# A change to a kernel

A Trainium2 kernel in raw Bass. Each change is traced through the code before it is run; then its result is given, and at the end why.

## The inputs

From the reference program:

~~~python
kernel_name = 'mk_adaln_d1_jaxref_r4_0fc955'
~~~

The reference program's inputs, by name, type and shape:

~~~text
L0_attn_x: float32 [2, 2048, 256]
L0_attn_ln_w: float32 [256]
L0_attn_ln_b: float32 [256]
L0_attn_f_W_in: float32 [1024, 256]
L0_attn_f_W_conv: float32 [512, 4]
L0_attn_f_b_conv: float32 [512]
L0_attn_f_W_x: float32 [48, 512]
L0_attn_f_W_dt: float32 [512, 16]
L0_attn_f_b_dt: float32 [512]
L0_attn_f_A_log: float32 [512, 16]
L0_attn_f_D: float32 [512]
L0_attn_f_W_out: float32 [256, 512]
L0_attn_b_W_in: float32 [1024, 256]
L0_attn_b_W_conv: float32 [512, 4]
L0_attn_b_b_conv: float32 [512]
L0_attn_b_W_x: float32 [48, 512]
L0_attn_b_W_dt: float32 [512, 16]
L0_attn_b_b_dt: float32 [512]
L0_attn_b_A_log: float32 [512, 16]
L0_attn_b_D: float32 [512]
L0_attn_b_W_out: float32 [256, 512]
L0_ffn_gate_w: float32 [8, 256]
L0_ffn_w1: float32 [8, 256, 256]
L0_ffn_b1: float32 [8, 256]
L0_ffn_w2: float32 [8, 256, 256]
L0_ffn_b2: float32 [8, 256]
L0_ffn_w3: float32 [8, 256, 256]
L0_ffn_b3: float32 [8, 256]
L0_ffn_sw1: float32 [512, 256]
L0_ffn_sw2: float32 [512, 256]
L0_ffn_sw3: float32 [256, 512]
L0_c: float32 [2, 256]
L0_wmod: float32 [256, 1536]
~~~

## The kernel

This version passes the check below. Parts that the changes do not touch are left out, as marked.

~~~python
from contextlib import ExitStack
import concourse.bass as bass
from concourse import mybir
ALU = mybir.AluOpType
ACT = mybir.ActivationFunctionType
AX_X = mybir.AxisListType.X
F32 = mybir.dt.float32
U32 = mybir.dt.uint32
I32 = mybir.dt.int32
P = 128
BATCH, SEQ, DM = 2, 2048, 256
DI = 2 * DM
# ... lines 13 to 16 left out
TB = 512
NBLK = BATCH * SEQ // TB
# ... lines 19 to 21 left out
NC = DI // P
GN = 4
NG = DS // GN
CH = P // GN
UNITS = NC * GN
STEPS = 2 * NBLK
ALL_UNITS = STEPS * UNITS
# ... lines 29 to 42 left out
ORDER = [0, 3, 1, 2, 4, 7, 5, 6]
X_LOADS = [0, 1, 2, 2, 3, 3, 3, 3]
LAST = NBLK - 1
ROUTE = 8
S_G, S_U, S_O = (3, 5), (4, 6), (7, 4)
F_CONST = 15
TAKEN = [n for n in range(NBLK) if n not in (SEG, NBLK - 1)] + [NBLK - 1, SEG]
XP_AT = [(15, 0), (15, 2), (3, 0), (3, 2)]
CONV_AT = [(2, 1), (2, 2), (5, 1), (6, 0)]
OUT_AT = [(4, 1), (5, 0)]
# ... lines 53 to 74 stand in the diff
BANK_USE = bank_uses()
MOD_ORDER = [(0, 0), (1, 0), (0, 1), (0, 2), (1, 1), (1, 2)]
# ... lines 77 to 87 stand in the diff
    return sum(keeps_state(u) for u in range(U + 1))
def mixer_and_experts(nc, A, out):
    with ExitStack() as top:
        sem = lambda name: top.enter_context(nc.semaphore(name))
        dram = lambda name, shape: nc.dram_tensor(name, shape, F32, kind="Internal").ap()
        xnT_dram = dram("xnT_scratch", (NBLK, P, KD * TB))
        t_dram = dram("t_scratch", (NBLK, P, NT * DM))
        bc_dram = dram("bc_scratch", (2, 2, 1, NG, GN, TB))
        dt_dram = dram("dt_scratch", (2, NC, GN, CH, TB))
        dtu_dram = dram("dtu_scratch", (2, CH, TB))
# ... lines 98 to 101 left out
        psum = top.enter_context(nc.psum_tensor("psum", [P, 8, TB], F32))
# ... lines 103 to 105 left out
        keep = lambda name, shape, dt=F32: top.enter_context(nc.sbuf_tensor(name, shape, dt))
        ident = keep("ident", [P, P])
        mix = ExitStack()
        sb2 = lambda name, shape, dt=F32: mix.enter_context(nc.sbuf_tensor(name, shape, dt))
# ... lines 110 to 121 left out
        neg_a = sb2("neg_a", [P, 2, UNITS, NG])
# ... lines 123 to 130 left out
        state = sb2("state", [P, 2, UNITS, NG, 1])
        sp_tmp = sb2("sp_tmp", [P, NC, TB])
        t_blk = sp_tmp[:, 0:2, :].rearrange("p a b -> p (a b)")
        x_dbl = sp_tmp[0:48, NC - 1, :]
        dt = sb2("dt", [P, NC, TB])
        dtu = dt
        with_decays = nc.sbuf_base
        dt_rep = sb2("dt_rep", [P, 2, GN, TB])
        dtu_rep = sb2("dtu_rep", [P, 1, TB])
# ... lines 140 to 170 left out
        before = sb3("before", [P, P])
# ... lines 172 to 240 left out
        part = lambda at, n, m: flat[:, at * DM:(at + n * m) * DM].rearrange("p (n d) -> p n d", n=n)
        hx = part(0, 4, 2)
        yt = part(8, 4, 1)
        xtT = part(12, 2, 1)
        hs = part(14, 2, 1)
        hsT = part(16, 2, 1)
        xt = flat[:, 18 * DM:18 * DM + 4 * ROW].rearrange("p (n d) -> p n d", n=4)
        row_gate = part(24, 2, 1)
# ... lines 249 to 279 left out
        xnT_full = sem("xnT_full")
        xnT_copied = sem("xnT_copied")
        xnT_stored = [sem("xnT_stored0"), sem("xnT_stored1")]
        xnT_loaded = [sem("xnT_loaded0"), sem("xnT_loaded1")]
        taps_loaded = [sem("taps_loaded0"), sem("taps_loaded1")]
        bank_full = [sem("bank_full0"), sem("bank_full1")]
        bank_free = [sem("bank_free0"), sem("bank_free1")]
        xp_ready = sem("xp_ready")
        bc_stored = sem("bc_stored")
        b_loaded = sem("b_loaded")
        c_loaded = sem("c_loaded")
        dt_stored = sem("dt_stored")
        dt_loaded = [sem("dt_loaded0"), sem("dt_loaded1")]
# ... lines 293 to 299 stand in the diff
        dtu_loaded = sem("dtu_loaded")
        xc_done = sem("xc_done")
        sz_done = sem("sz_done")
        pool_mult_done = sem("pool_mult_done")
        vector_mult_done = sem("vector_mult_done")
        exp_done = sem("exp_done")
        scan_done = sem("scan_done")
        prod_done = sem("prod_done")
# ... lines 308 to 376 left out
        def take_bank(pe, kind, q, index):
            n = BANK_USE[kind, q, index]
            if n >= 2:
                pe.wait_ge(bank_free[n % 2], n // 2)
            return PS_P + n % 2, bank_full[n % 2]
        def filled(eng, kind, q, index):
            n = BANK_USE[kind, q, index]
            eng.wait_ge(bank_full[n % 2], n // 2 + 1)
            return PS_P + n % 2, bank_free[n % 2]
        def drained(eng, kind, q, index):
            n = BANK_USE[kind, q, index]
            eng.wait_ge(bank_free[n % 2], n // 2 + 1)
        def turn_bank(n, kd):
            return PS_Y if n == LAST else 2 * ((n - 1) % 2) + kd
        def mult_ready(eng, U):
            if on_pool(U):
                eng.wait_ge(pool_mult_done, pool_mults(U))
# ... lines 394 to 398 left out
        def b_ready(eng, U):
            eng.wait_ge(b_loaded, 16 * GN * (U // UNITS + 1))
# ... lines 401 to 413 left out
        def _(sp):
# ... lines 415 to 439 left out
            def load_xnT(q):
# ... lines 441 to 443 left out
                filled(sp, "z", q - 2, 3)
                sp.dma_start(xnT[:, q % 2].rearrange("p k t -> p (k t)"), xnT_dram[block_of(q)]
                             ).then_inc(xnT_loaded[q % 2], 16)
            def load_taps(q, c):
                if NC * q + c >= 2:
                    filled(sp, "conv", *divmod(NC * q + c - 2, NC))
                sp.dma_start(taps[:, c % 2].rearrange("p t m -> p (t m)"), taps_dram[NC * (q % 2) + c]
                             ).then_inc(taps_loaded[c % 2], 16)
            def spread_rows(q):
                drained(sp, "xdbl", q, 0)
                if q >= 2:
                    sp.wait_ge(b_loaded, 16 * GN * (q - 1))
                    sp.wait_ge(c_loaded, 16 * GN * (q - 1))
# ... lines 457 to 460 left out
                if q >= 2:
                    last = UNITS * (q - 1) - 1
                    mult_ready(sp, last)
                    mult_ready(sp, last - 1)
                    sp.wait_ge(prod_done, last + 1)
                for wide, is_c, loaded in ((b_rep, 0, b_loaded), (c_rep, 1, c_loaded)):
                    for a in range(GN):
                        sp.dma_start(wide[q % 2][a * CH:(a + 1) * CH, :, :],
# ... lines 469 to 475 stand in the diff
            def spread_dt(q, c):
                G = NC * q + c
                sp.wait_ge(dt_stored, 16 * (G + 1))
                if G >= 2:
                    sp.wait_ge(exp_done, NG * GN * (G - 1))
# ... lines 481 to 503 stand in the diff
                    drained(sp, "out", q, b)
                sp.dma_start(t_dram[block_of(q)], t_blk).then_inc(t_stored, 16)
            for k in range(6):
                load_taps(*divmod(k, NC))
            spread_rows(0)
            store_dt(0, 0)
# ... lines 510 to 531 stand in the diff
                spread_dt(q, 3)
                if q + 2 < STEPS:
# ... lines 534 to 545 stand in the diff
            sp.wait_ge(prod_done, UNITS * (STEPS - 1))
            sp.wait_ge(chunk_summed, NC * (STEPS - 1))
            sp.wait_ge(mod_stored, 16)
            for dst, name in ((gate, "gate"), (fmod, None)):
                sp.dma_start(dst[:], mod_dram if name is None else A[name]).then_inc(f_gate_loaded, 16)
            def load_block(p):
                n = TAKEN[p]
                if p >= 2:
# ... lines 554 to 569 left out
            store_sum(STEPS - 1)
            sp.wait_ge(t_stored, 16 * STEPS)
# ... lines 572 to 612 left out
        def _(pool):
            nc.gpsimd.memset(ident[:], 0.0).then_inc(consts, 1)
# ... lines 615 to 617 left out
            nc.gpsimd.affine_select(out=ident[:], in_=ident[:], compare_op=ALU.not_equal, fill=1.0,
                                    base=0, pattern=[[-1, P]], channel_multiplier=1).then_inc(consts, 1)
            nc.gpsimd.memset(no_halo[:], 0.0).then_inc(zeroed, 1)
            for n, away in enumerate(range(-P + CH, P, CH)):
# ... lines 622 to 624 left out
            def power(n, ln):
                part = slice(ORDER[n] * NT, (ORDER[n] + 1) * NT)
                pool.wait_ge(p1_var, 2 * n + ln + 1)
                nc.gpsimd.tensor_tensor(rstd[:, ln, part], rstd[:, ln, part], minus_half[:], ALU.pow
# ... lines 629 to 632 left out
            for D in range(2):
                if D == 1:
                    power(0, 0)
                for c in range(NC):
                    nc.gpsimd.tensor_tensor(
                        taps_out[:, NC * D + c], ident[:].rearrange("p (a m) -> p a m", a=1).broadcast_to((P, TAPS, P)),
                        w_conv[:, D, c, :].rearrange("p (t a) -> p t a", a=1).broadcast_to((P, TAPS, P)),
                        ALU.mult).then_inc(taps_built, 1)
            power(0, 1)
# ... lines 642 to 651 stand in the diff
            def multiply(U):
                n = pool_mults(U)
                pool.wait_ge(dtu_loaded, 16 * GN * n)
                b_ready(pool, U)
                dbu_free(pool, U)
                nc.gpsimd.tensor_tensor(dbu[:, U % DBU, :, :], dtu_rep[:].broadcast_to((P, NG, TB)),
                                        b_rep[U // UNITS % 2][:], ALU.mult).then_inc(pool_mult_done, 1)
            def weigh(U):
                q = U // UNITS
                if U % UNITS == 0:
                    pool.wait_ge(c_loaded, 16 * GN * (q + 1))
# ... lines 663 to 694 left out
                    pool.wait_ge(f_count, 5)
                    nc.gpsimd.tensor_copy(tile_no[:], count_i[:]).then_inc(f_const, 1)
                    nc.gpsimd.tensor_copy(token_no[:], token_i[:]).then_inc(f_const, 1)
                    nc.gpsimd.tensor_copy(landed[:], landed_i[:].rearrange("p a b -> p (a b)")).then_inc(f_const, 1)
                if t == 9:
                    nc.gpsimd.tensor_copy(trash_no[:], trash_i[:]).then_inc(f_const, 1)
                    nc.gpsimd.tensor_copy(region[:], region_i[:]).then_inc(f_const, 1)
                    nc.gpsimd.tensor_copy(carry[:], region_i[:]).then_inc(f_const, 1)
# ... lines 703 to 737 stand in the diff
            for p in range(2):
                norm_power(p)
            def scatter(p, k):
                n, m = TAKEN[p], 2 * p + k
                pool.wait_ge(a_slots, m + 1)
                pool.wait_ge(scaled, (NT + 2) * (m + 1))
                for tt in range(NT):
                    nc.gpsimd.indirect_dma_start(
# ... lines 746 to 761 left out
            def tiles(s, r):
# ... lines 763 to 773 left out
                nc.gpsimd.indirect_dma_start(
                    out, bass.IndirectOffsetOnAxis(ap=target_u[:, r:r + 1], axis=0), yt[:, r % 4, :], None,
                    compute_op=ALU.add).then_inc(y_stored[r % 4], 16)
            tile_loop(pool, tiles)
        @block.scalar
        def _(act):
# ... lines 780 to 787 left out
            for b, j, parts in ((0, 0, (0, 1)), (1, 0, (0, 1)), (0, 1, (None,)), (0, 2, (1, 0)), (1, 1, (None,)),
                                (1, 2, (1, 0))):
                act.wait_ge(mod_full, mod_order(b, j) + 1)
                for n, add in enumerate(parts):
# ... lines 792 to 794 left out
                    if add:
                        nc.scalar.activation(out_, in_, ACT.Identity, bias=1.0).then_inc(mod_copied, 1)
                    else:
                        nc.scalar.activation(out_, in_, ACT.Copy).then_inc(mod_copied, 1)
# ... lines 799 to 801 left out
            for D in range(2):
                for c in range(NC):
                    nc.scalar.activation(diag_d[:, D, c, :], ident[:], ACT.Copy, scale=d_skip[:, D, c:c + 1]
                                         ).then_inc(diag_done, 1)
            act.wait_ge(neg_a_done, 1)
            nc.scalar.activation(neg_a[:], neg_a[:], ACT.Copy, scale=-1.0).then_inc(neg_a_done, 1)
            act.wait_ge(ln_loaded, 32)
            def copy_turned(n, kd):
                act.wait_ge(xnT_full, KD * n + kd + 1)
                if n == 0:
                    bank, free = filled(act, "turn", 0, kd)
                else:
                    bank, free = turn_bank(n, kd), None
# ... lines 815 to 817 left out
                nc.scalar.activation(dst, psum[:, bank, :], ACT.Identity, scale=ln_w[:, kd:kd + 1],
                                     bias=ln_b[:, kd:kd + 1]).then_inc(xnT_copied, 1)
                if n == 0:
                    act.wait_ge(xnT_copied, kd + 1)
                    act.sem_inc(free, 1)
# ... lines 823 to 834 left out
            def copy_xp(q, c):
                k = NC * q + c
                D = q % 2
                before, body, after = ((slice(0, HALO), slice(HALO, HALO + TB), slice(TB - HALO, TB)) if D == 0 else
                                       (slice(TB, TB + HALO), slice(0, TB), slice(0, HALO)))
                if k >= 2:
                    filled(act, "conv", *divmod(k - 2, NC))
                if q // 2 % SEG == 0:
                    nc.scalar.activation(xp[:, c % 2, before], no_halo[:], ACT.Copy).then_inc(xp_ready, 1)
                else:
                    act.wait_ge(xp_ready, 3 * (k - 2 * NC + 1))
                    nc.scalar.activation(xp[:, c % 2, before], halo[:, D, c, :], ACT.Copy).then_inc(xp_ready, 1)
                bank, free = filled(act, "x", q, c)
                nc.scalar.activation(xp[:, c % 2, body], psum[:, bank, :], ACT.Copy).then_inc(xp_ready, 1)
                act.wait_ge(xp_ready, 3 * k + 2)
                nc.scalar.activation(halo[:, D, c, :], xp[:, c % 2, body][:, after], ACT.Copy).then_inc(xp_ready, 1)
                act.sem_inc(free, 1)
            def copy_z(q, c):
                if c == 0 and q > 0:
                    filled(act, "out", q - 1, 1)
# ... lines 855 to 857 left out
                bank, free = filled(act, "z", q, c)
                nc.scalar.activation(sz[:, c, :], psum[:, bank, :], ACT.Copy).then_inc(free, 1)
            def copy_out(q, b):
                bank, free = filled(act, "out", q, b)
                nc.scalar.activation(t_blk[:, b * TB:(b + 1) * TB], psum[:, bank, :], ACT.Copy).then_inc(free, 1)
            def silu_z(q):
                for c in (NC - 2, NC - 1):
                    drained(act, "z", q, c)
                nc.scalar.activation(sz[:], sz[:], ACT.Silu).then_inc(sz_done, 1)
                nc.scalar.preload_act_table_set(EXP_AND_LN)
            def copy_conv(q, c):
                if c == 0 and q >= 2:
                    act.wait_ge(chunk_summed, NC * (q - 1))
                bank, free = filled(act, "conv", q, c)
                nc.scalar.activation(xc[:, q % 2, c, :], psum[:, bank, :], ACT.Identity,
                                     bias=b_conv[:, q % 2, c:c + 1]).then_inc(free, 1)
            def silu_xc(q):
                for c in (NC - 2, NC - 1):
                    drained(act, "conv", q, c)
# ... lines 877 to 889 stand in the diff
                    act.wait_ge(bc_stored, 16 * (q + 1))
                bank, free = filled(act, "dt", q, c)
                nc.scalar.activation(dt[:, c, :], psum[:, bank, :], ACT.Relu,
                                     bias=b_dt[:, q % 2, c:c + 1]).then_inc(sp_relu, 1)
                nc.scalar.activation(sp_tmp[:, c, :], psum[:, bank, :], ACT.Abs,
# ... lines 895 to 905 stand in the diff
                act.wait_ge(scan_done, NG * (U + 1))
                nc.scalar.activation(state[:, q % 2, u, :, :], hst[:, U % RING, :, last:last + 1], ACT.Copy
                                     ).then_inc(state_saved, 1)
            def decay(U, i):
                q, u = divmod(U, UNITS)
                G, j = divmod(U, GN)
                K = NG * U + i
                if j == 0 and i == 0:
                    act.wait_ge(dt_loaded[G % 2], 16 * GN * (G // 2 + 1))
                if K >= 4:
                    act.wait_ge(scan_done, K - 3)
                nc.scalar.activation(psum[:, PS_A + i, :], dt_rep[:, G % 2, j, :], ACT.Exp,
# ... lines 918 to 924 left out
            copy_block(1)
            for c in range(2, NC):
                copy_xp(0, c)
            copy_block(2)
            for c in range(2, NC):
                copy_conv(0, c)
            silu_xc(0)
# ... lines 932 to 941 stand in the diff
            copy_block(5)
            act.wait_ge(w_late, 32)
            nc.scalar.activation(w_out[:], w_out[:], ACT.Copy, scale=0.5).then_inc(w_out_done, 1)
            copy_block(6)
            act.wait_ge(neg_a_done, 2)
            for T in range(ALL_UNITS):
                q, t = divmod(T, UNITS)
                ahead = q + 1 < STEPS
                for n in range(NG):
                    if n == 3 and T > 0 and keeps_state(T - 1):
                        save_state(T - 1)
                    decay(T, n)
                    if T == 0 and n == 3:
                        copy_block(LAST)
                    if q > 0 and (t, n) in OUT_AT:
                        copy_out(q - 1, OUT_AT.index((t, n)))
                    if (t, n) in Z_AT:
                        copy_z(q, Z_AT.index((t, n)))
                    if (t, n) == SILU_Z_AT:
                        silu_z(q)
                    if ahead:
                        if (t, n) in CONV_AT:
                            copy_conv(q + 1, CONV_AT.index((t, n)))
                        if (t, n) == SILU_X_AT:
                            silu_xc(q + 1)
                        if (t, n) in XP_AT[2:]:
                            copy_xp(q + 1, XP_AT.index((t, n)))
                        if (t, n) == XDBL_AT:
# ... lines 970 to 977 stand in the diff
            act.wait_ge(pool_mult_done, pool_mults(ALL_UNITS - 1))
            act.wait_ge(f_const, F_CONST)
            nc.scalar.activation(send[:].rearrange("p m t d -> p (m t d)"),
                                 no_halo[:, 0:1].broadcast_to((P, 4 * NT * ROW)), ACT.Copy).then_inc(trash_set, 1)
            act.wait_ge(trash_set, 1)
            nc.scalar.activation(trash[:, :, DM], trash_no[:], ACT.Copy).then_inc(trash_set, 1)
            def turned(n):
                if n >= 2:
                    act.wait_ge(s_u_full, NC * (n - 1))
                for kd in range(KD):
                    act.wait_ge(t_full[kd], n + 1)
                    nc.scalar.activation(h2T[:, n % 2, kd, :], psum[:, kd, :], ACT.Copy).then_inc(t_free[kd], 1)
# ... lines 990 to 998 left out
            def scale_tokens(p, k):
# ... lines 1000 to 1005 left out
                for tt in range(NT):
                    t = n * NT + tt
                    nc.scalar.activation(send[:, m % 4, tt, 0:DM], h2[:, t, :], ACT.Copy, scale=weight[:, k, t:t + 1]
                                         ).then_inc(scaled, 1)
                nc.scalar.activation(send[:, m % 4, :, DM], token_no[:, rows_of(n)], ACT.Copy).then_inc(scaled, 1)
                nc.scalar.activation(send[:, m % 4, :, DM + 1:ROW],
                                     batch_flag[:, n // SEG:n // SEG + 1, :].broadcast_to((P, NT, BATCH)), ACT.Copy
                                     ).then_inc(scaled, 1)
            copy_out(STEPS - 1, 0)
            for n in range(NBLK):
                turned(n)
                if n == 0:
                    copy_out(STEPS - 1, 1)
# ... lines 1019 to 1030 left out
            def copy_tile(s, r):
# ... lines 1032 to 1034 left out
                nc.scalar.activation(xtT[:, r % 2, :], psum[:, r % 2, 0:DM], ACT.Copy).then_inc(xtT_copied, 1)
# ... lines 1036 to 1040 left out
            def begin_gate(s, r, m):
# ... lines 1042 to 1044 left out
                nc.scalar.activation(row_gate[:, r % 2, :], fmod[:, 0, 3, :], ACT.Copy, scale=xt[:, r % 4, DM + 1:DM + 2]
                                     ).then_inc(gate_begun, 1)
            def copy_hidden(s, r):
# ... lines 1048 to 1050 left out
                nc.scalar.activation(hsT[:, r % 2, :], psum[:, 4 + r % 2, 0:DM], ACT.Copy).then_inc(hsT_copied, 1)
# ... lines 1052 to 1067 left out
        def _(dve):
            def statistics(ln, n):
# ... lines 1070 to 1081 left out
                part = slice(k * NT, (k + 1) * NT)
                nc.vector.tensor_scalar(rstd[:, ln, part], mv[:, ln, part, 1], EPS, None, ALU.add).then_inc(p1_var, 1)
            def modulate(n):
# ... lines 1085 to 1092 left out
                for tt in range(NT):
                    tile = H[:, k * NT + tt, :]
                    dve.wait_ge(p1_scaled, NT * n + tt + 1)
                    nc.vector.scalar_tensor_tensor(tile, tile, rstd[:, 0, k * NT + tt:k * NT + tt + 1], mod[:, b, 0, :],
                                                   ALU.mult, ALU.add).then_inc(h_done, 1)
# ... lines 1098 to 1106 left out
            def bound_gates():
                dve.wait_ge(mod_copied, 10)
                for n, j in enumerate((2, 5)):
# ... lines 1110 to 1116 left out
                    nc.vector.scalar_tensor_tensor(mod[:, :, j, :], mod_sign[:], -1.0, mod_abs[:], ALU.add, ALU.mult
# ... lines 1118 to 1132 left out
            def multiply(U):
# ... lines 1134 to 1136 left out
                nc.vector.tensor_tensor(dbu[:, U % DBU, :, :],
                                        psum[:, PS_U:PS_U + 1, :].broadcast_to((P, NG, TB)),
                                        b_rep[U // UNITS % 2][:], ALU.mult).then_inc(vector_mult_done, 1)
            def scan(U, i):
                q, u = divmod(U, UNITS)
                backward = q % 2 == 1
                if i == 0:
                    mult_ready(dve, U)
                    if U >= RING:
                        dve.wait_ge(chunk_summed, (U - RING) // GN + 1)
                start = 0.0 if q // 2 % SEG == 0 else state[:, q % 2, u, i, :]
                dve.wait_ge(exp_done, NG * U + i + 1)
                nc.vector.tensor_tensor_scan(
                    time_order(hst[:, U % RING, i, :], backward), time_order(psum[:, PS_A + i, :], backward),
                    time_order(dbu[:, U % DBU, i, :], backward), start, ALU.mult, ALU.add).then_inc(scan_done, 1)
            def row(n, j, count):
                return fmod[:, n // SEG, j:j + 1, :].broadcast_to((P, count, DM))
            def norm_statistics(p):
# ... lines 1155 to 1160 left out
                nc.vector.tensor_tensor(block_x1, block_x1, tin[:, half], ALU.add).then_inc(f_x1, 1)
# ... lines 1162 to 1168 left out
                nc.vector.tensor_scalar(fvar[:, half], fmv[:, half, :, 1], EPS, None, ALU.add).then_inc(f_var, 1)
            def norm_apply(p):
# ... lines 1171 to 1176 left out
                for tt in range(NT):
                    t = n * NT + tt
                    dve.wait_ge(f_norm, NT * p + tt + 1)
                    nc.vector.scalar_tensor_tensor(h2[:, t, :], h2[:, t, :], frstd[:, half, tt:tt + 1],
                                                   fmod[:, n // SEG, 1, :], ALU.mult, ALU.add).then_inc(f_h2, 1)
# ... lines 1182 to 1190 left out
            def rank_experts(p):
# ... lines 1192 to 1199 left out
                chain(nc.vector.tensor_reduce(fsum[:], sc, axis=AX_X, op=ALU.add))
# ... lines 1201 to 1210 left out
                chain(nc.vector.tensor_tensor(cmp_gt[:], cmp_gt[:], cmp_eq[:], ALU.add))
                chain(nc.vector.tensor_reduce(rank[:, rows_of(n), :], cmp_gt[:], axis=AX_X, op=ALU.add))
# ... lines 1213 to 1220 left out
            def place_tokens(p):
# ... lines 1222 to 1224 left out
                counted(nc.vector.tensor_tensor(
                    place[:], psum[:, 2, NT * NE:2 * NT * NE].rearrange("p (t e) -> p t e", t=NT),
                    carry[:].rearrange("p (a e) -> p a e", a=1).broadcast_to((P, NT, NE)), ALU.add))
                settle()
                nc.vector.tensor_tensor(carry[:], carry[:], psum[:, 2, 2 * NT * NE:2 * NT * NE + NE], ALU.add
# ... lines 1230 to 1237 left out
                for k in range(2):
                    nc.vector.tensor_reduce(weight[:, k, rows], picked_w[:, k], axis=AX_X, op=ALU.add
                                            ).then_inc(a_weights, 1)
                for k in range(2):
                    counted(nc.vector.tensor_reduce(slot[:, k, rows], picked[:, k], axis=AX_X, op=ALU.add))
# ... lines 1243 to 1252 left out
            def add_shared(j):
                for b in range(2):
# ... lines 1255 to 1263 left out
                    nc.vector.tensor_tensor(half_x1, half_x1, o_tmp[:], ALU.add).then_inc(s_x1, 1)
# ... lines 1265 to 1267 left out
            for T in range(ALL_UNITS):
                q, t = divmod(T, UNITS)
                if T + 1 < ALL_UNITS and not on_pool(T + 1):
                    multiply(T + 1)
                if T == 2:
# ... lines 1273 to 1275 left out
                for i in range(NG):
                    scan(T, i)
# ... lines 1278 to 1287 left out
            dve.wait_ge(scan_done, NG * ALL_UNITS)
            h = hst[:, (ALL_UNITS - 1) % RING, :, :]
            nc.vector.tensor_tensor(h, h, c_rep[(STEPS - 1) % 2][:], ALU.mult).then_inc(prod_done, 1)
# ... lines 1291 to 1294 left out
            gate_y(STEPS - 1, NC - 1)
# ... lines 1296 to 1325 left out
            counted(nc.vector.tensor_reduce(n_tiles[:], cmp_n, axis=AX_X, op=ALU.add))
            settle()
            counted(nc.vector.tensor_tensor(n_before[:], lower[:], across(n_tiles[:], NE), ALU.mult))
            counted(nc.vector.tensor_scalar(jump[:], n_tiles[:], -float(P), float(REGION), ALU.mult, ALU.add))
            settle()
            counted(nc.vector.tensor_reduce(end_tile[:], n_before[:], axis=AX_X, op=ALU.add))
            settle()
            counted(nc.vector.tensor_tensor(end_tile[:], end_tile[:], n_tiles[:], ALU.add))
# ... lines 1334 to 1338 left out
            counted(nc.vector.tensor_reduce(expert[:], cmp_s[:], axis=AX_X, op=ALU.add))
# ... lines 1340 to 1344 left out
            counted(nc.vector.tensor_reduce(first_row[:], jumps[:], axis=AX_X, op=ALU.add))
            settle()
            nc.vector.scalar_tensor_tensor(first_row_u[:], tile_no[:], float(P), first_row[:], ALU.mult, ALU.add
                                           ).then_inc(a_tables, 1)
            nc.vector.scalar_tensor_tensor(follows_u[:, 1:TILES], changes[:, 1:TILES], 16.0, landed[:, 0:TILES - 1],
                                           ALU.mult, ALU.add).then_inc(a_tables, 1)
# ... lines 1351 to 1355 left out
            def bias_hidden(s, r):
# ... lines 1357 to 1360 left out
                nc.vector.tensor_tensor(hx[:, r % 4:r % 4 + 1, :], psum[:, 2 + r % 2:3 + r % 2, :],
                                        b13[:, bass.ds(e, 1), :], ALU.add).then_inc(hx_done, 1)
                nc.vector.tensor_copy(target_u[:, r:r + 1], xt[:, r % 4, DM:DM + 1]).then_inc(target_kept, 1)
            def gate_rows(s, r):
                dve.wait_ge(gate_begun, s + 1)
                nc.vector.scalar_tensor_tensor(row_gate[:, r % 2, :], fmod[:, 1, 3, :], xt[:, r % 4, DM + 2:DM + 3],
                                               row_gate[:, r % 2, :], ALU.mult, ALU.add).then_inc(gate_done, 1)
# ... lines 1368 to 1371 left out
            def bias_result(s, r):
# ... lines 1373 to 1376 left out
                nc.vector.tensor_tensor(yt[:, r % 4:r % 4 + 1, :], psum[:, 6 + r % 2:7 + r % 2, 0:DM],
                                        b2[:, bass.ds(e, 1), :], ALU.add).then_inc(y_biased, 1)
# ... lines 1379 to 1391 left out
        def _(pe):
# ... lines 1393 to 1400 left out
            def turn_xn(n, kd):
                if kd == 0:
                    pe.wait_ge(p1_norm, NT * (n + 1))
                if n == 0:
                    bank = take_bank(pe, "turn", 0, kd)[0]
                else:
                    bank = turn_bank(n, kd)
# ... lines 1408 to 1413 left out
                for tt in range(NT):
                    ins = nc.tensor.transpose(psum[:, bank, tt * P:(tt + 1) * P],
                                              xn[:, n % 3, tt, kd * P:(kd + 1) * P], ident[:])
# ... lines 1417 to 1423 left out
            def project_x(q, c):
# ... lines 1425 to 1433 left out
                bank, full = take_bank(pe, "x", q, c)
                for k in range(KD):
                    ins = nc.tensor.matmul(psum[:, bank, :], w_in[:, q % 2, k, c * P:(c + 1) * P],
                                           xnT[:, q % 2, k, :], start=(k == 0), stop=(k == KD - 1))
                ins.then_inc(full, 1)
            def project_z(q, c):
                bank, full = take_bank(pe, "z", q, c)
                for k in range(KD):
                    ins = nc.tensor.matmul(psum[:, bank, :], w_in[:, q % 2, k, DI + c * P:DI + (c + 1) * P],
                                           xnT[:, q % 2, k, :], start=(k == 0), stop=(k == KD - 1))
                ins.then_inc(full, 1)
            def convolve(q, c):
# ... lines 1446 to 1448 left out
                bank, full = take_bank(pe, "conv", q, c)
                for j in range(TAPS):
                    at = j if q % 2 == 0 else HALO - j
                    ins = nc.tensor.matmul(psum[:, bank, :], taps[:, c % 2, j, :], xp[:, c % 2, at:at + TB],
                                           start=(j == 0), stop=(j == TAPS - 1))
                ins.then_inc(full, 1)
            def project_out(q, b):
# ... lines 1456 to 1458 left out
                bank, full = take_bank(pe, "out", q, b)
                nc.tensor.matmul(psum[:, bank, :], ident[:], t_blk[:, b * TB:(b + 1) * TB], start=True, stop=False)
                for half in range(2):
                    tok = slice((2 * b + half) * P, (2 * b + half + 1) * P)
                    for c in range(NC):
                        ins = nc.tensor.matmul(psum[:, bank, half * DM:(half + 1) * DM],
                                               sz[:, c, tok], w_out[:, q % 2, c, :],
                                               start=False, stop=(half == 1 and c == NC - 1))
                ins.then_inc(full, 1)
            def project_xdbl(q):
                pe.wait_ge(xc_done, q + 1)
                bank, full = take_bank(pe, "xdbl", q, 0)
                for c in range(NC):
                    ins = nc.tensor.matmul(psum[0:48, bank, :], w_x[:, q % 2, c, :], xc[:, q % 2, c, :],
                                           start=(c == 0), stop=(c == NC - 1))
                ins.then_inc(full, 1)
            def project_dt(q, c):
                if c == 0:
                    drained(pe, "xdbl", q, 0)
                bank, full = take_bank(pe, "dt", q, c)
# ... lines 1479 to 1484 stand in the diff
                if j == 0:
                    pe.wait_ge(dtu_done, G + 1)
                if U > 0:
                    pe.wait_ge(vector_mult_done, vector_mults(U) - 1)
                part = slice(CH * j, CH * (j + 1))
                nc.tensor.matmul(psum[:, PS_U, :], same[part, :], dtu[part, c, :], start=True, stop=True
                                 ).then_inc(u_full, 1)
            def sum_chunk(G):
                q, c = divmod(G, NC)
                if G > 0:
                    pe.wait_ge(yg_done, G)
                nc.tensor.matmul(psum[:, PS_Y, :], diag_d[:, q % 2, c, :], xc[:, q % 2, c, :], start=True, stop=False)
                pe.wait_ge(prod_done, GN * (G + 1))
                for i in range(NG):
                    for j in range(GN):
                        ins = nc.tensor.matmul(psum[CH * j:CH * (j + 1), PS_Y, :], same[:, 0:CH],
                                               hst[:, (GN * G + j) % RING, i, :], start=False, stop=(i == NG - 1))
# ... lines 1502 to 1507 left out
            turn_block(1)
            for c in range(2, NC):
                project_x(0, c)
            turn_block(2)
            for c in range(2, NC):
                convolve(0, c)
            turn_block(3)
            pe.wait_ge(w_loaded, 16 * 5)
# ... lines 1516 to 1521 stand in the diff
            turn_block(5)
            turn_block(6)
            pe.wait_ge(same_set, 8)
            spread_input(0)
            convolve(1, 0)
            turn_xn(LAST, 0)
            spread_input(1)
# ... lines 1529 to 1532 left out
            for T in range(ALL_UNITS):
                q, t = divmod(T, UNITS)
                ahead = q + 1 < STEPS
                if ahead:
                    if t == 0:
                        convolve(q + 1, 1)
                    if t == 2:
                        project_x(q + 1, 2)
                    if t == 5:
# ... lines 1542 to 1554 stand in the diff
                    project_z(q, 0)
                if t == 7:
                    project_z(q, 2)
                if q + 2 < STEPS:
                    if t == 14:
                        project_x(q + 2, 0)
                    if t == 15:
                        convolve(q + 2, 0)
                if t % GN == 1 and T > GN:
                    sum_chunk(T // GN - 1)
                if T + 2 < ALL_UNITS and not on_pool(T + 2):
                    spread_input(T + 2)
                if t == 2 and ahead:
                    project_x(q + 1, 3)
                if t == 3 and q > 0:
                    project_out(q - 1, 1)
                if t == 4 and ahead:
                    convolve(q + 1, 2)
                if t == 6:
# ... lines 1574 to 1579 stand in the diff
                n = TAKEN[p]
                pe.wait_ge(f_h2, NT * (p + 1))
                for kd in range(KD):
                    if p > 0:
                        pe.wait_ge(t_free[kd], p)
                    for tt in range(NT):
                        ins = nc.tensor.transpose(psum[:, kd, tt * P:(tt + 1) * P],
                                                  h2[:, n * NT + tt, kd * P:(kd + 1) * P], ident[:])
# ... lines 1588 to 1609 left out
            def shared_hidden(c, j):
                for bank, w, free, full in ((S_G[c % 2], sw1, s_silu, s_g_full), (S_U[c % 2], sw2, s_u, s_u_full)):
                    if NC * j + c > 1:
                        pe.wait_ge(free, NC * j + c - 1)
                    if bank == S_O[1] and j > 0:
                        pe.wait_ge(s_o_mul, 2 * j)
                    for k in range(KD):
                        ins = nc.tensor.matmul(psum[:, bank, :], w[:, k, c * P:(c + 1) * P], h2T[:, j % 2, k, :],
                                               start=(k == 0), stop=(k == KD - 1))
                    ins.then_inc(full, 1)
            def shared_out(j):
                pe.wait_ge(s_u, NC * (j + 1))
                for b in range(2):
                    if b == 0 and j > 0:
                        pe.wait_ge(s_o_mul, 2 * j - 1)
                    for half in range(2):
                        tok = slice((2 * b + half) * P, (2 * b + half + 1) * P)
# ... lines 1627 to 1632 left out
            sum_chunk(ALL_UNITS // GN - 1)
            project_out(STEPS - 1, 0)
            turn(0)
            project_out(STEPS - 1, 1)
# ... lines 1637 to 1639 left out
            for b in range(2):
                drained(pe, "out", STEPS - 1, b)
# ... lines 1642 to 1660 left out
            def turn_tile(s, r, m):
# ... lines 1662 to 1664 left out
                for k in range(KD):
                    ins = nc.tensor.transpose(psum[:, r % 2, k * P:(k + 1) * P], xt[:, r % 4, k * P:(k + 1) * P], ident[:])
# ... lines 1667 to 1677 left out
            def turn_hidden(s, r):
# ... lines 1679 to 1681 left out
                for k in range(KD):
                    ins = nc.tensor.transpose(psum[:, 4 + r % 2, k * P:(k + 1) * P],
                                              hs[:, r % 2, k * P:(k + 1) * P], ident[:])
# ... lines 1685 to 1711 left out
def states_on_partitions(w):
    w = w.reshape(NC * GN, CH, NG, GN)
    return w.transpose(3, 1, 0, 2).reshape(P, UNITS, NG)
def lay_out(inputs):
# ... lines 1716 to 1719 left out
    out = {
        "x": a["attn_x"].reshape(NBLK, NT, P, DM).transpose(0, 2, 1, 3).reshape(NBLK, P, NT * DM),
        "cT": on_partitions(a["c"].T),
# ... lines 1723 to 1725 left out
        "w_in": stack([on_partitions(w.T) for w in both("W_in")]),
        "w_x": stack([on_partitions(w.T) for w in (np.concatenate([both("W_x")[0][DR:], both("W_x")[0][:DR]]),
                                                   both("W_x")[1])]),
        "w_dt": np.concatenate([both("W_dt")[1].T, np.zeros((DR, DI), np.float32), both("W_dt")[0].T]),
        "w_out": stack([on_partitions(w.T) for w in both("W_out")]),
# ... lines 1731 to 1735 left out
        "gate": on_partitions(a["ffn_gate_w"].T),
        "sw1": on_partitions(a["ffn_sw1"].T),
        "sw2": on_partitions(a["ffn_sw2"].T),
        "sw3": on_partitions(a["ffn_sw3"].T),
    }
    w = {n: stack([on_partitions(w.T) for w in a["ffn_w" + n]]) for n in "123"}
# ... lines 1742 to 1759 left out
~~~

## The check

Each version is built for the chip and then run in the instruction-level simulator with its race detector on. The run must end, and the outputs must be finite and agree with the reference within bounds. A version can fail by a data race, a semaphore race, a deadlock, NaN or inf, wrong values, a read of memory that it has not written, or a refusal by the build. The simulator fills memory that was never written with NaN and refuses most reads of bytes that still belong to an earlier tile. The race detector takes semaphore waits and drains, with what follows from them, as order. Queue order serves between TensorE's matmuls and transposes, except in the row-tile case below; on another engine it does not order a compute instruction's write after an earlier compute instruction's read, whatever the distance. It also counts as data races, when nothing orders them, two engines on one PSUM bank and 32-partition quadrant, reads included; two matmuls from different row tiles of one tiling mode into one bank and quadrant; and two Pool instructions in which different Q7 cores both read or both write the same 16 partitions, the cores being counted from each operand's start partition. A wait on an engine's compute instruction covers its earlier compute instructions. Most reads of SBUF or PSUM bytes last written under another tensor's name are refused, padding included.

## Change 1, to the kernel above

~~~diff
--- before.py
+++ after.py
@@ -53,22 +53,23 @@
 SILU_X_AT = (6, 3)
 Z_AT = [(7, 1), (7, 3), (8, 1), (8, 3)]
 SILU_Z_AT = (8, 3)
-XDBL_AT = (9, 1)
-DT_AT = [(11, 0), (11, 1), (11, 3), (13, 2)]
+XDBL_AT = (9, 0)
+DT_AT = [(10, 1), (11, 0), (12, 0), (13, 1)]
+COPY_DT_AT = [(11, 2), (12, 2), (13, 3), (14, 2)]
 EXP_AND_LN = "natural_log_exp_and_others"
-LOG_AT = [(11, 3), (13, 3)]
-LOG_PART = [slice(0, NC - 1), slice(NC - 1, NC)]
-FIRST_LOG = [slice(0, 1), slice(1, NC)]
+POOL_UNITS = (3, 7, 9, 11, 15)
+def softplus_uses(q):
+    return [("dt", q, 0), ("dt", q, 1), ("sum", q, 0), ("dt", q, 2), ("sum", q, 1), ("dt", q, 3), ("sum", q, 2), ("sum", q, 3)]
 def bank_uses():
     uses = [("turn", 0, 0), ("turn", 0, 1), ("x", 0, 0), ("x", 0, 1), ("conv", 0, 0), ("conv", 0, 1), ("x", 0, 2), ("x", 0, 3),
-            ("conv", 0, 2), ("conv", 0, 3), ("xdbl", 0, 0)] + [("dt", 0, c) for c in range(NC)]
+            ("conv", 0, 2), ("conv", 0, 3), ("xdbl", 0, 0)] + softplus_uses(0)
     uses += [("x", 1, 0), ("x", 1, 1), ("conv", 1, 0)]
     for q in range(STEPS):
         uses += [("conv", q + 1, 1), ("x", q + 1, 2), ("x", q + 1, 3), ("out", q - 1, 0), ("out", q - 1, 1)]
         uses += [("conv", q + 1, 2), ("conv", q + 1, 3)]
         uses += [("z", q, c) for c in range(NC)]
         uses += [("xdbl", q + 1, 0)]
-        uses += [("dt", q + 1, c) for c in range(NC)]
+        uses += softplus_uses(q + 1)
         uses += [("x", q + 2, 0), ("x", q + 2, 1), ("conv", q + 2, 0)]
     uses += [("out", STEPS - 1, 0), ("out", STEPS - 1, 1)]
     return {use: n for n, use in enumerate(u for u in uses if 0 <= u[1] < STEPS)}
@@ -77,11 +78,11 @@
 def mod_order(b, j):
     return MOD_ORDER.index((b, j))
 def on_pool(U):
-    return U % GN == GN - 1
+    return U % UNITS in POOL_UNITS
 def vector_mults(U):
     return U + 1 - pool_mults(U)
 def pool_mults(U):
-    return (U + 1) // GN
+    return len(POOL_UNITS) * (U // UNITS) + sum(u <= U % UNITS for u in POOL_UNITS)
 def keeps_state(U):
     return U // UNITS // 2 % SEG < SEG - 1
 def states_kept(U):
@@ -293,7 +294,6 @@
         sp_relu = sem("sp_relu")
         sp_exp = sem("sp_exp")
         sp_done = sem("sp_done")
-        dt_done = sem("dt_done")
         dtu_done = sem("dtu_done")
         u_full = sem("u_full")
         dtu_stored = sem("dtu_stored")
@@ -469,7 +469,7 @@
                                      bc_dram[q % 2, is_c, :, :, a, :].broadcast_to((CH, NG, TB))
                                      ).then_inc(loaded, 16)
             def store_dt(q, c):
-                sp.wait_ge(dt_done, NC * q + c + 1)
+                drained(sp, "sum", q, c)
                 if q >= 2:
                     sp.wait_ge(dt_loaded[c % 2], 16 * GN * ((NC * (q - 2) + c) // 2 + 1))
                 sp.dma_start(dt_dram[q % 2, c].rearrange("j d t -> (j d) t"), dt[:, c, :]).then_inc(dt_stored, 16)
@@ -481,23 +481,25 @@
                 for a in range(GN):
                     sp.dma_start(dt_rep[a * CH:(a + 1) * CH, c % 2, :, :],
                                  dt_dram[q % 2, c].rearrange("j d t -> d j t")).then_inc(dt_loaded[c % 2], 16)
-            def spread_dtu(q, c):
-                G = NC * q + c
-                sp.wait_ge(dtu_done, G + 1)
-                if G >= 2:
-                    sp.wait_ge(dtu_loaded, 16 * GN * (G - 1))
-                sp.dma_start(dtu_dram[G % 2], dtu[P - CH:P, c, :]).then_inc(dtu_stored, 16)
-                sp.wait_ge(dtu_stored, 16 * (G + 1))
-                if G > 0:
-                    sp.wait_ge(pool_mult_done, G)
+            def spread_dtu(q, u):
+                c, j = divmod(u, GN)
+                n = pool_mults(UNITS * q + u)
+                sp.wait_ge(dtu_done, NC * q + c + 1)
+                if n > 2:
+                    sp.wait_ge(dtu_loaded, 16 * GN * (n - 2))
+                sp.dma_start(dtu_dram[n % 2], dtu[CH * j:CH * (j + 1), c, :]).then_inc(dtu_stored, 16)
+                sp.wait_ge(dtu_stored, 16 * n)
+                if n > 1:
+                    sp.wait_ge(pool_mult_done, n - 1)
                 for a in range(GN):
-                    sp.dma_start(dtu_rep[a * CH:(a + 1) * CH, 0, :], dtu_dram[G % 2]).then_inc(dtu_loaded, 16)
+                    sp.dma_start(dtu_rep[a * CH:(a + 1) * CH, 0, :], dtu_dram[n % 2]).then_inc(dtu_loaded, 16)
             def load_sum(q):
                 if q > 0:
                     sp.wait_ge(t_stored, 16 * q)
                 else:
                     sp.wait_ge(h_stored, 16 * NBLK)
-                sp.wait_ge(dt_done, NC * min(q + 1, STEPS - 1) + 2)
+                for c in range(2):
+                    drained(sp, "sum", min(q + 1, STEPS - 1), c)
                 sp.dma_start(t_blk, t_dram[block_of(q)]).then_inc(t_loaded, 16)
             def store_sum(q):
                 for b in range(2):
@@ -510,22 +512,23 @@
             spread_dt(0, 0)
             sp.wait_ge(mod_step, 8)
             sp.dma_start(mod_dram, mod[:, :, 2:6, :]).then_inc(mod_stored, 16)
-            spread_dtu(0, 0)
+            spread_dtu(0, POOL_UNITS[0])
             store_dt(0, 1)
+            store_dt(0, 2)
             for q in range(STEPS):
                 spread_dt(q, 1)
-                store_dt(q, 2)
+                store_dt(q, 3)
                 if q + 1 < STEPS:
                     load_taps(q + 1, 2)
                     load_taps(q + 1, 3)
                 if q > 0:
                     load_sum(q - 1)
-                spread_dtu(q, 1)
+                spread_dtu(q, 7)
                 spread_dt(q, 2)
-                store_dt(q, 3)
                 if q > 0:
                     store_sum(q - 1)
-                spread_dtu(q, 2)
+                spread_dtu(q, 9)
+                spread_dtu(q, 11)
                 if q + 2 < STEPS:
                     load_taps(q + 2, 0)
                     load_taps(q + 2, 1)
@@ -534,12 +537,13 @@
                     load_xnT(q + 2)
                 if q + 1 < STEPS:
                     spread_rows(q + 1)
-                spread_dtu(q, 3)
+                spread_dtu(q, 15)
                 if q + 1 < STEPS:
                     store_dt(q + 1, 0)
                     spread_dt(q + 1, 0)
-                    spread_dtu(q + 1, 0)
                     store_dt(q + 1, 1)
+                    spread_dtu(q + 1, 3)
+                    store_dt(q + 1, 2)
             load_sum(STEPS - 1)
             filled(sp, "z", STEPS - 1, NC - 1)
             sp.wait_ge(xp_ready, 3 * NC * STEPS)
@@ -642,10 +646,6 @@
             for n in range(1, LAST):
                 for ln in range(2):
                     power(n, ln)
-            def add_dt(q, c):
-                part = LOG_PART if q > 0 else FIRST_LOG
-                pool.wait_ge(sp_done, 2 * q + (1 if c < part[0].stop else 2))
-                nc.gpsimd.tensor_tensor(dt[:, c, :], dt[:, c, :], sp_tmp[:, c, :], ALU.add).then_inc(dt_done, 1)
             def step_input(q, c):
                 pool.wait_ge(dt_stored, 16 * (NC * q + c + 1))
                 nc.gpsimd.tensor_tensor(dtu[:, c, :], dt[:, c, :], xc[:, q % 2, c, :], ALU.mult).then_inc(dtu_done, 1)
@@ -703,35 +703,24 @@
             def norm_power(p):
                 pool.wait_ge(f_var, p + 1)
                 nc.gpsimd.tensor_tensor(frstd[:, p % 2], fvar[:, p % 2], minus_half3[:], ALU.pow).then_inc(f_rstd, 1)
-            add_dt(0, 0)
             power(LAST, 0)
             step_input(0, 0)
             power(LAST, 1)
-            add_dt(0, 1)
             step_input(0, 1)
             for T in range(ALL_UNITS):
                 q, t = divmod(T, UNITS)
                 ahead = q + 1 < STEPS
-                if t % GN == 1:
+                if T + 2 < ALL_UNITS and on_pool(T + 2):
                     multiply(T + 2)
-                if ahead:
-                    if t == 12:
-                        add_dt(q + 1, 0)
-                    if t == 13:
-                        step_input(q + 1, 0)
-                    if t == 14:
-                        add_dt(q + 1, 1)
+                if t == 12 and ahead:
+                    step_input(q + 1, 0)
                 if T > 0:
                     weigh(T - 1)
                 if t == 0:
-                    add_dt(q, 2)
-                if t == 3:
                     step_input(q, 2)
-                if t == 4:
-                    add_dt(q, 3)
-                if t == 7:
+                if t == 6:
                     step_input(q, 3)
-                if t == 15 and ahead:
+                if t == 14 and ahead:
                     step_input(q + 1, 1)
                 if q == STEPS - 1:
                     constants(t)
@@ -877,13 +866,15 @@
                 nc.scalar.activation(xc[:, q % 2], xc[:, q % 2], ACT.Silu).then_inc(xc_done, 1)
                 nc.scalar.preload_act_table_set(EXP_AND_LN)
             def copy_x_dbl(q):
-                act.wait_ge(dt_done, NC * q)
+                if q > 0:
+                    drained(act, "sum", q - 1, NC - 1)
                 bank, free = filled(act, "xdbl", q, 0)
                 nc.scalar.activation(x_dbl, psum[0:48, bank, :], ACT.Copy).then_inc(free, 1)
             def softplus(q, c):
+                k = NC * q + c
                 if q > 0:
                     act.wait_ge(u_full, vector_mults(UNITS * (q - 1) + GN * c + 2))
-                    act.wait_ge(dtu_stored, 16 * (NC * (q - 1) + c + 1))
+                    act.wait_ge(dtu_stored, 16 * pool_mults(UNITS * (q - 1) + GN * c + GN - 1))
                 if c == 0 and q >= 2:
                     act.wait_ge(t_stored, 16 * (q - 1))
                 if c == NC - 1:
@@ -895,11 +886,11 @@
                                      bias=b_dt[:, q % 2, c:c + 1]).then_inc(free, 1)
                 drained(act, "dt", q, c)
                 nc.scalar.activation(sp_tmp[:, c, :], sp_tmp[:, c, :], ACT.Exp, scale=-1.0).then_inc(sp_exp, 1)
-            def softplus_log(q, part):
-                chunks = LOG_PART[part] if q > 0 else FIRST_LOG[part]
-                act.wait_ge(sp_exp, NC * q + chunks.stop)
-                nc.scalar.activation(sp_tmp[:, chunks, :], sp_tmp[:, chunks, :], ACT.Ln, bias=1.0
-                                     ).then_inc(sp_done, 1)
+                act.wait_ge(sp_exp, k + 1)
+                nc.scalar.activation(sp_tmp[:, c, :], sp_tmp[:, c, :], ACT.Ln, bias=1.0).then_inc(sp_done, 1)
+            def copy_dt(q, c):
+                bank, free = filled(act, "sum", q, c)
+                nc.scalar.activation(dt[:, c, :], psum[:, bank, :], ACT.Copy).then_inc(free, 1)
             def save_state(U):
                 q, u = divmod(U, UNITS)
                 last = TB - 1 if q % 2 == 0 else 0
@@ -932,10 +923,13 @@
             copy_block(3)
             copy_x_dbl(0)
             softplus(0, 0)
-            softplus_log(0, 0)
-            for c in range(1, NC):
-                softplus(0, c)
-            softplus_log(0, 1)
+            copy_dt(0, 0)
+            softplus(0, 1)
+            softplus(0, 2)
+            copy_dt(0, 1)
+            softplus(0, 3)
+            copy_dt(0, 2)
+            copy_dt(0, 3)
             copy_block(4)
             for c in range(2):
                 copy_xp(1, c)
@@ -970,8 +964,8 @@
                             copy_x_dbl(q + 1)
                         if (t, n) in DT_AT:
                             softplus(q + 1, DT_AT.index((t, n)))
-                        if (t, n) in LOG_AT:
-                            softplus_log(q + 1, LOG_AT.index((t, n)))
+                        if (t, n) in COPY_DT_AT:
+                            copy_dt(q + 1, COPY_DT_AT.index((t, n)))
                     if q + 2 < STEPS and (t, n) in XP_AT[:2]:
                         copy_xp(q + 2, XP_AT.index((t, n)))
             act.wait_ge(scan_done, NG * ALL_UNITS)
@@ -1479,6 +1473,12 @@
                 rows = slice(ROWS, ROWS + DR) if q % 2 == 0 else slice(0, DR)
                 nc.tensor.matmul(psum[:, bank, :], w_dt[rows, c * P:(c + 1) * P], x_dbl[rows, :],
                                  start=True, stop=True).then_inc(full, 1)
+            def sum_parts(q, c):
+                pe.wait_ge(sp_relu, NC * q + c + 1)
+                bank, full = take_bank(pe, "sum", q, c)
+                nc.tensor.matmul(psum[:, bank, :], ident[:], dt[:, c, :], start=True, stop=False)
+                pe.wait_ge(sp_done, NC * q + c + 1)
+                nc.tensor.matmul(psum[:, bank, :], ident[:], sp_tmp[:, c, :], start=False, stop=True).then_inc(full, 1)
             def spread_input(U):
                 G, j = divmod(U, GN)
                 c = G % NC
@@ -1516,6 +1516,9 @@
             project_xdbl(0)
             for c in range(NC):
                 project_dt(0, c)
+                if c > 0:
+                    sum_parts(0, c - 1)
+            sum_parts(0, NC - 1)
             turn_block(4)
             for c in range(2):
                 project_x(1, c)
@@ -1542,13 +1545,8 @@
                         convolve(q + 1, 3)
                     if t == 8:
                         project_xdbl(q + 1)
-                    if t == 10:
-                        project_dt(q + 1, 0)
-                        project_dt(q + 1, 1)
-                    if t == 11:
-                        project_dt(q + 1, 2)
-                    if t == 13:
-                        project_dt(q + 1, 3)
+                    if t in range(9, 9 + NC):
+                        project_dt(q + 1, t - 9)
                 if t == 3 and q > 0:
                     project_out(q - 1, 0)
                 if t == 6:
@@ -1574,6 +1572,8 @@
                     project_z(q, 1)
                 if t == 7:
                     project_z(q, 3)
+                if t in range(10, 10 + NC) and ahead:
+                    sum_parts(q + 1, t - 10)
                 if t == 14 and q + 2 < STEPS:
                     project_x(q + 2, 1)
             def turn(p):
~~~

### Trace

1. Hunks in order.
   - Tables: `XDBL_AT`, `DT_AT`, new `COPY_DT_AT`, `POOL_UNITS = (3, 7, 9, 11, 15)`, `softplus_uses`, `bank_uses`.
   - `on_pool` and `pool_mults` follow `POOL_UNITS`.
   - Semaphore `dt_done` is removed.
   - `store_dt` waits on the "sum" drain.
   - `spread_dtu` goes by unit, with `dtu_dram[n % 2]` and `dtu_rep`; `load_sum` waits on two "sum" drains.
   - SP order: `store_dt(0, 2)` moves before the loop, `store_dt(q, 3)` moves before `spread_dt(q, 2)`, and `store_dt(q + 1, 2)` moves to the end of the trip.
   - Pool: `add_dt` goes, and `multiply` and `step_input` move.
   - ACT: `copy_x_dbl` wait, `softplus` with its own Ln, new `copy_dt`, new order.
   - PE: new `sum_parts` (ident matmuls of `dt` and `sp_tmp`), new places for `project_dt`.

2. Do the bank numbers match the PE order? Startup uses 0 to 10 end at xdbl. Then come dt0=11, dt1=12, sum0=13, dt2=14, sum1=15, dt3=16, sum2=17, sum3=18. PE issues dt0, dt1, sum0, dt2, sum1, dt3, sum2, sum3, which is the same order. ACT drains 11, 13, 12, 14, 15, 16, 17, 18, so each parity is ascending. In the loop PE has t=9 dt0; t=10 dt1, sum0; t=11 dt2, sum1; t=12 dt3, sum2; t=13 sum3. The z uses end at t=7, xdbl is at t=8 and x(q+2) is at t=14. The table matches.

3. Can the startup stall? sum0 (13) needs dt0 freed and `sp_done` 1, both from `softplus(0, 0)`. dt2 (14) needs dt1 freed by `softplus(0, 1)`, which follows `copy_dt(0, 0)`, and that needs only sum0. sum1 needs sum0 freed and `sp_done` 2. dt3 needs `softplus(0, 2)`, sum2 needs `copy_dt(0, 1)`, sum3 needs dt3 freed. ACT's order meets each of these in turn.

4. Is the new accumulation sound? The first matmul has `start=True`, the second `start=False, stop=True`, and PE has no instruction between them. The operands are SBUF and the output is one bank. `pe.wait_ge(sp_relu, NC * q + c + 1)` and the `sp_done` wait cover the two producers. `copy_dt` then overwrites `dt[:, c, :]` after `filled(act, "sum", q, c)`, so PE has finished reading it.

5. Aliases in `sp_tmp`. `x_dbl` lies in chunk 3. `copy_x_dbl` waits for the drain of sum(q-1, 3), which follows the PE read. `t_blk` lies in chunks 0 and 1. `load_sum` waits for sums 0 and 1 of the next step, and `softplus(q, 0)` for q >= 2 waits `t_stored` 16·(q-1). Both directions are covered.

6. Reuse of `dt` as `dtu`. The last vector units of the chunks are 2, 6, 10 and 14, and the last Pool units are 3, 7, 11 and 15. The waits `vector_mults(... + GN * c + 2)` and `pool_mults(... + GN * c + GN - 1)` name exactly these. Chunk 2 has two Pool units, 9 and 11, and the second covers the first.

7. `spread_dtu` by number. For q=0, n = 1, 2, 3, 4, 5; for q=1 n starts at 6. At n=3 it waits `dtu_loaded` 64; load 2 began only after `pool_mult_done` 1, and that multiply had waited for `dtu_loaded` 64. The two loads' increments therefore cannot mix here. `dtu_stored` is waited in full at 16·n before the next store.

8. Does `dt_stored` still mean what its waits say? The removed order was: store 1, `spread_dt(q, 1)` waiting for store 1, then store 2, `spread_dt(q, 2)` waiting for store 2, then store 3. At most one store was in flight. The new SP startup is:
   - `store_dt(0, 0)`, then `spread_dt(0, 0)` waits `dt_stored` 16;
   - `store_dt(0, 1)`, increment 16, total 32;
   - `store_dt(0, 2)`, increment 16, total 48;
   - trip 0: `spread_dt(0, 1)` with `sp.wait_ge(dt_stored, 16 * (G + 1))`, G=1, so 32.

   Between stores 1 and 2 the only wait is `drained(sp, "sum", 0, 2)`, since the `dt_loaded` wait needs q >= 2. That drain comes from ACT's `copy_dt(0, 2)`, whose ancestors include sum2, `softplus(0, 2)`, `softplus(0, 3)` and the bank uses. None of them waits for `dt_stored` 32. Store 2 can thus be issued while store 1 is in flight.

9. Can the wait for 32 then be met wrongly? Each store moves 128 partitions and increments one semaphore. The Trainium skill's DMA page says a DMA's engines finish independently, that completion is not FIFO per issuing engine, and that two DMAs in flight on one semaphore can fill the count before the earlier has landed. With store 0 worth 16, a count of 32 can be 10 from store 1 and 6 from store 2. `spread_dt(0, 1)` would then read `dt_dram[0, 1]` before it is all written. Different increments can meet one wait, so this is a semaphore race.

10. Is the Pool exposed too? `step_input(0, 1)` has `pool.wait_ge(dt_stored, 16 * (NC * q + c + 1))` = 32, with store 2 possibly in flight; it overwrites `dt[:, 1, :]`, the source of store 1. A middle trip repeats the fault. At the end of trip q comes `store_dt(q+1, 1)`, then `spread_dtu(q+1, 3)`, whose `dtu_done` wait concerns chunk 0, then `store_dt(q+1, 2)`. The full `dtu_stored` wait in `spread_dtu(q+1, 3)` stands between stores 1 and 2 there, but no such wait stands between stores 2 and 3. Then `store_dt(q, 3)` can be in flight with store 2 while Pool's `step_input(q, 2)` waits 16·(4q+3). The q >= 2 wait on `dt_loaded` concerns two steps back and does not help.

11. Could a deadlock be met first? At T=10 PE has issued `spread_input(12)` before `sum_parts(q+1, 0)`, and ACT's softplus at (10, 1) needs only scans of unit 9. `spread_dtu(q, 15)` needs `step_input(q, 3)` at t=6 and Pool's multiply of unit 11 at T=9. `store_dt(q+1, 0)` follows it and feeds `step_input` at t=12. `spread_dtu(q+1, 3)` needs that and the multiply of unit 15 at T=13. No cycle appears. The lines of `dbu_free` are left out.

12. Weighing. Banks, aliases and values hold on the printed lines. The moved stores leave two DMAs in flight on `dt_stored` while SP and Pool wait for the count of the first. The first place is the wait for 32 at startup, and no printed line orders store 2 after store 1. The data race on `dt_dram` or `dt` is its consequence. The forecast is a report of a semaphore race.

Verdict before the run: it fails with a semaphore race (chance of passing: 7 in 100).

### Result

The version failed with a semaphore race.

~~~text
SemaphoreRace: SP (I-116) waits for semaphore $149 dt_stored >= 32, which can be met by SP (I-112) (incremented it to 32) and also by SP (I-114) (incremented it to 48): on hardware the wait may pass after either.
~~~

## Trying a fix

Steps 8 and 9 found this fault: SP's I-116 is the wait for `dt_stored` 32 in `spread_dt(0, 1)`, while I-112 and I-114 are `store_dt(0, 1)` and `store_dt(0, 2)`. A wait in `store_dt` for all earlier stores also cures the middle trips and Pool's `step_input`.

~~~diff
--- before.py
+++ after.py
@@ -471,4 +471,6 @@
             def store_dt(q, c):
                 drained(sp, "sum", q, c)
+                if q + c > 0:
+                    sp.wait_ge(dt_stored, 16 * (NC * q + c))
                 if q >= 2:
                     sp.wait_ge(dt_loaded[c % 2], 16 * GN * ((NC * (q - 2) + c) // 2 + 1))
~~~

Store k now starts only after SP has seen 16·k, so its increments come after all those that the SP or Pool wait for store k-1 counts. The stores run in the order of NC·q + c, so each count can be reached. Each new wait names only stores already issued on SP, so it adds no cycle. The remaining risk is a fault that this race hid, for instance around the left-out `dbu_free` under the new Pool units. Chance of passing: 77 in 100.

The patched version passed the check.

The pass confirms the cause, and the wait cures the fault; the patched version was not run on a chip. It orders more than needed: store 2 can no longer be in flight with store 1, nor store 3 with store 2, though `dt_stored` split by `c % 2` would allow both. For `c` 0 and 1 the new wait repeats one already made in `spread_dt`. The fault that the forecast feared around `dbu_free` did not show.

## Why change 1 failed

The message names a breach of this rule: a wait for a count must not be reachable through an increment ordered neither after the wait nor after the increments it counts. The Trainium skill's DMA page agrees for two DMAs in flight on one semaphore. Before the change, `spread_dt(q, 1)` waited before `store_dt(q, 2)` was issued. A chip would be harmed: `dt_rep` could be loaded from a partly written `dt_dram` (not run).

The trace in hindsight. The forecast was right. Steps 8 and 9 decided it, with the very wait for 32 and the totals 32 and 48; step 10 rightly adds the Pool wait (not run apart from the rest).

Step 4 is false in "PE has no instruction between them": `pe.wait_ge(sp_done, NC * q + c + 1)` stands between the matmuls, though no other matmul does. Step 11 is false in "needs only scans of unit 9": `softplus` also waits for `u_full`, `dtu_stored` and a filled "dt" bank. Neither affects the verdict.

Step 11 leaves `dbu_free` open as left out. The patched version settles that the bank order, aliases and slot waits pass the check, and that no deadlock is met.

To carry over. When DMAs that share one completion semaphore are moved earlier and an intermediate count of it is waited for, check that a full wait for the earlier DMAs still stands before the next one on that semaphore is issued, or give DMAs that may be in flight together semaphores of their own; otherwise the intermediate count no longer shows which DMA has landed.
